# Second attention: reordered per-group schedule, and new start conditions for the RMS-norm squares on ScalarE

A Trainium2 kernel in raw Bass, reviewed for correctness before it was run.

## The reference

~~~python
import numpy as np
import jax
import jax.numpy as jnp
def _softmax(x, axis=-1):
    return jax.nn.softmax(x, axis=axis)
def _gelu(x):
    return jax.nn.gelu(x, approximate=True)
def _silu(x):
    return jax.nn.silu(x)
def _sigmoid(x):
    return jax.nn.sigmoid(x)
def _layernorm(x, axis=-1, eps=1e-05):
    m = jnp.mean(x, axis=axis, keepdims=True)
    v = jnp.var(x, axis=axis, keepdims=True)
    return (x - m) / jnp.sqrt(v + eps)
def _scatter_add(tgt, idx, src, axis=0):
    return tgt.at[idx].add(src)
def _segment_sum(src, seg, n):
    return jax.ops.segment_sum(src, seg, n)
kernel_name = 'mk_adaln_attn_ffn_d1_seqx_r8_47701f'
def setup_inputs(seed: int=0):
    np.random.seed(seed)
    _w = jnp.asarray
    def _rec_inputs():
        import jax
        import jax.numpy as jnp
        _rk = jax.random.key(seed)
        x = -0.000125 + 0.9999 * jax.random.normal(jax.random.fold_in(_rk, 1), (8, 128, 512), jnp.float32)
        _lenS = 128 - jax.random.randint(jax.random.fold_in(_rk, 7), (8,), 0, max(1, 128 // 4) + 1, jnp.int32)
        _lenS2 = 128 - jax.random.randint(jax.random.fold_in(_rk, 8), (8,), 0, max(1, 128 // 4) + 1, jnp.int32)
        itok_B_3_7 = jax.random.randint(jax.random.fold_in(_rk, 11), (8,), 3, 8, jnp.int32)
        itok_Bx16_0_63 = jax.random.randint(jax.random.fold_in(_rk, 12), (8, 16), 0, 64, jnp.int32)
        itok_B_207_1644 = jax.random.randint(jax.random.fold_in(_rk, 13), (8,), 207, 1645, jnp.int32)
        return (x, itok_B_3_7, itok_Bx16_0_63, itok_B_207_1644)
    x, itok_B_3_7, itok_Bx16_0_63, itok_B_207_1644 = _rec_inputs()
    def _L0_cond_setup():
        import jax, jax.numpy as jnp
        import numpy as np
        MAX_LORAS, OUT, IN = (8, 512, 512)
        B, S = (4, 256)
        key = jax.random.key(seed)
        k1, k2, k3 = jax.random.split(key, 3)
        x = jax.random.normal(k1, (B, S, IN), dtype=jnp.float32)
        weight = jax.random.normal(k2, (MAX_LORAS, OUT, IN), dtype=jnp.float32) * 0.02
        adapter_ids = jax.random.randint(k3, (B,), 0, MAX_LORAS, dtype=jnp.int32)
        return {'x': x, 'weight': weight, 'adapter_ids': adapter_ids}
    _L0_cond_all = _L0_cond_setup()
    _L0_cond_in = {k: v for k, v in _L0_cond_all.items() if k in ('weight',)}
    del _L0_cond_all
    def _L0_attn_setup():
        import jax, jax.numpy as jnp
        import numpy as np
        B, S, D = (2, 256, 512)
        NH, NKV = (32, 8)
        HD = D // NH
        NREP = NH // NKV
        SCALE = HD ** (-0.5)
        key = jax.random.key(seed)
        kx, kq, kk, kv, ko = jax.random.split(key, 5)
        s = 0.02
        return {'x': jax.random.normal(kx, (B, S, D), dtype=jnp.float32), 'wq': jax.random.normal(kq, (D, NH * HD), dtype=jnp.float32) * s, 'wk': jax.random.normal(kk, (D, NKV * HD), dtype=jnp.float32) * s, 'wv': jax.random.normal(kv, (D, NKV * HD), dtype=jnp.float32) * s, 'wo': jax.random.normal(ko, (NH * HD, D), dtype=jnp.float32) * s}
    _L0_attn_all = _L0_attn_setup()
    _L0_attn_in = {k: v for k, v in _L0_attn_all.items() if k in ('wq', 'wk', 'wv', 'wo')}
    del _L0_attn_all
    def _L0_cond2_setup():
        import jax, jax.numpy as jnp
        import numpy as np
        B, S, HID = (4, 128, 512)
        D, HQ, HK = (128, 32, 8)
        PAGES, PSIZE, NPP = (64, 32, 16)
        THETA = 10000.0
        EPS = 1e-06
        SCALE = 1.0 / float(np.sqrt(D))
        def _rmsnorm(t, w):
            var = jnp.mean(t * t, axis=-1, keepdims=True)
            return t * jax.lax.rsqrt(var + EPS) * w
        def _rope(t, pos):
            inv_freq = 1.0 / THETA ** (jnp.arange(0, D, 2, dtype=jnp.float32) / D)
            freqs = pos[..., None].astype(jnp.float32) * inv_freq
            cos = jnp.cos(freqs)[:, :, None, :]
            sin = jnp.sin(freqs)[:, :, None, :]
            t1, t2 = (t[..., :D // 2], t[..., D // 2:])
            return jnp.concatenate([t1 * cos - t2 * sin, t2 * cos + t1 * sin], axis=-1)
        key = jax.random.key(seed)
        ks = jax.random.split(key, 10)
        x = jax.random.normal(ks[0], (B, S, HID), jnp.float32)
        Wq = jax.random.normal(ks[1], (HQ * D, HID), jnp.float32) * 0.02
        Wk = jax.random.normal(ks[2], (HK * D, HID), jnp.float32) * 0.02
        Wv = jax.random.normal(ks[3], (HK * D, HID), jnp.float32) * 0.02
        Wo = jax.random.normal(ks[4], (HID, HQ * D), jnp.float32) * 0.02
        q_norm_w = jax.random.uniform(ks[5], (D,), jnp.float32)
        k_norm_w = jax.random.uniform(ks[6], (D,), jnp.float32)
        k_cache = jax.random.normal(ks[7], (PAGES, PSIZE, HK, D), jnp.float32)
        v_cache = jax.random.normal(ks[8], (PAGES, PSIZE, HK, D), jnp.float32)
        block_table = jnp.arange(B * NPP, dtype=jnp.int32).reshape(B, NPP)
        cache_seqlens = jax.random.randint(ks[9], (B,), 0, 475).astype(jnp.int32)
        return dict(x=x, Wq=Wq, Wk=Wk, Wv=Wv, Wo=Wo, q_norm_w=q_norm_w, k_norm_w=k_norm_w, k_cache=k_cache, v_cache=v_cache, block_table=block_table, cache_seqlens=cache_seqlens)
    _L0_cond2_all = _L0_cond2_setup()
    _L0_cond2_in = {k: v for k, v in _L0_cond2_all.items() if k in ('Wq', 'Wk', 'Wv', 'Wo', 'q_norm_w', 'k_norm_w', 'k_cache', 'v_cache')}
    del _L0_cond2_all
    def _L0_ffn_setup():
        import jax, jax.numpy as jnp
        import numpy as np
        B, T, D_IN, D_OUT = (8, 256, 512, 512)
        N_LORAS, RANK = (16, 32)
        SCALING = 1.0
        key = jax.random.key(seed)
        ks = jax.random.split(key, 8)
        std = 1.0 / D_IN ** 0.5
        x = jax.random.normal(ks[0], (B, T, D_IN), dtype=jnp.float32)
        idx = jax.random.randint(ks[1], (B,), 0, N_LORAS)
        gate = jax.nn.one_hot(idx, N_LORAS, dtype=jnp.float32)
        kernel = jax.random.normal(ks[2], (D_IN, D_OUT), dtype=jnp.float32) * std
        bias = jnp.zeros((D_OUT,), dtype=jnp.float32)
        lora_A = jax.random.normal(ks[3], (N_LORAS, RANK, D_IN), dtype=jnp.float32) * std
        lora_B = jax.random.normal(ks[4], (N_LORAS, D_OUT, RANK), dtype=jnp.float32) * 0.01
        lora_A_shared = jax.random.normal(ks[5], (RANK, D_IN), dtype=jnp.float32) * std
        lora_B_shared = jax.random.normal(ks[6], (D_OUT, RANK), dtype=jnp.float32) * 0.01
        return {'x': x, 'gate': gate, 'kernel': kernel, 'bias': bias, 'lora_A': lora_A, 'lora_B': lora_B, 'lora_A_shared': lora_A_shared, 'lora_B_shared': lora_B_shared}
    _L0_ffn_all = _L0_ffn_setup()
    _L0_ffn_in = {k: v for k, v in _L0_ffn_all.items() if k in ('gate', 'kernel', 'bias', 'lora_A', 'lora_B', 'lora_A_shared', 'lora_B_shared')}
    del _L0_ffn_all
    return {'x': x, 'itok_B_3_7': itok_B_3_7, 'itok_Bx16_0_63': itok_Bx16_0_63, 'itok_B_207_1644': itok_B_207_1644, 'L0_cond_weight': _L0_cond_in['weight'], 'L0_attn_wq': _L0_attn_in['wq'], 'L0_attn_wk': _L0_attn_in['wk'], 'L0_attn_wv': _L0_attn_in['wv'], 'L0_attn_wo': _L0_attn_in['wo'], 'L0_cond2_Wq': _L0_cond2_in['Wq'], 'L0_cond2_Wk': _L0_cond2_in['Wk'], 'L0_cond2_Wv': _L0_cond2_in['Wv'], 'L0_cond2_Wo': _L0_cond2_in['Wo'], 'L0_cond2_q_norm_w': _L0_cond2_in['q_norm_w'], 'L0_cond2_k_norm_w': _L0_cond2_in['k_norm_w'], 'L0_cond2_k_cache': _L0_cond2_in['k_cache'], 'L0_cond2_v_cache': _L0_cond2_in['v_cache'], 'L0_ffn_gate': _L0_ffn_in['gate'], 'L0_ffn_kernel': _L0_ffn_in['kernel'], 'L0_ffn_bias': _L0_ffn_in['bias'], 'L0_ffn_lora_A': _L0_ffn_in['lora_A'], 'L0_ffn_lora_B': _L0_ffn_in['lora_B'], 'L0_ffn_lora_A_shared': _L0_ffn_in['lora_A_shared'], 'L0_ffn_lora_B_shared': _L0_ffn_in['lora_B_shared']}
def reference(x, itok_B_3_7, itok_Bx16_0_63, itok_B_207_1644, L0_cond_weight, L0_attn_wq, L0_attn_wk, L0_attn_wv, L0_attn_wo, L0_cond2_Wq, L0_cond2_Wk, L0_cond2_Wv, L0_cond2_Wo, L0_cond2_q_norm_w, L0_cond2_k_norm_w, L0_cond2_k_cache, L0_cond2_v_cache, L0_ffn_gate, L0_ffn_kernel, L0_ffn_bias, L0_ffn_lora_A, L0_ffn_lora_B, L0_ffn_lora_A_shared, L0_ffn_lora_B_shared):
    import jax
    import jax.numpy as jnp
    def _L0_cond_ref(x, weight, adapter_ids):
        import jax, jax.numpy as jnp
        import numpy as np
        MAX_LORAS, OUT, IN = (8, 512, 512)
        B, S = (4, 256)
        w = weight[adapter_ids]
        return jnp.einsum('bsi,boi->bso', x, w)
    def _L0_attn_ref(x, wq, wk, wv, wo):
        import jax, jax.numpy as jnp
        import numpy as np
        B, S, D = (2, 256, 512)
        NH, NKV = (32, 8)
        HD = D // NH
        NREP = NH // NKV
        SCALE = HD ** (-0.5)
        b, s, _ = x.shape
        q = (x @ wq).reshape(b, s, NH, HD)
        k = (x @ wk).reshape(b, s, NKV, HD)
        v = (x @ wv).reshape(b, s, NKV, HD)
        k = jnp.repeat(k, NREP, axis=2)
        v = jnp.repeat(v, NREP, axis=2)
        scores = jnp.einsum('bihd,bjhd->bhij', q, k) * SCALE
        causal = jnp.tril(jnp.ones((s, s), dtype=bool))
        scores = jnp.where(causal, scores, jnp.finfo(scores.dtype).min)
        attn = jax.nn.softmax(scores, axis=-1)
        out = jnp.einsum('bhij,bjhd->bihd', attn, v)
        out = out.reshape(b, s, NH * HD)
        return out @ wo
    def _L0_cond2_ref(x, Wq, Wk, Wv, Wo, q_norm_w, k_norm_w, k_cache, v_cache, block_table, cache_seqlens):
        import jax, jax.numpy as jnp
        import numpy as np
        B, S, HID = (4, 128, 512)
        D, HQ, HK = (128, 32, 8)
        PAGES, PSIZE, NPP = (64, 32, 16)
        THETA = 10000.0
        EPS = 1e-06
        SCALE = 1.0 / float(np.sqrt(D))
        def _rmsnorm(t, w):
            var = jnp.mean(t * t, axis=-1, keepdims=True)
            return t * jax.lax.rsqrt(var + EPS) * w
        def _rope(t, pos):
            inv_freq = 1.0 / THETA ** (jnp.arange(0, D, 2, dtype=jnp.float32) / D)
            freqs = pos[..., None].astype(jnp.float32) * inv_freq
            cos = jnp.cos(freqs)[:, :, None, :]
            sin = jnp.sin(freqs)[:, :, None, :]
            t1, t2 = (t[..., :D // 2], t[..., D // 2:])
            return jnp.concatenate([t1 * cos - t2 * sin, t2 * cos + t1 * sin], axis=-1)
        bsz, seqlen, _ = x.shape
        q = jnp.einsum('bsd,ed->bse', x, Wq).reshape(bsz, seqlen, HQ, D)
        k = jnp.einsum('bsd,ed->bse', x, Wk).reshape(bsz, seqlen, HK, D)
        v = jnp.einsum('bsd,ed->bse', x, Wv).reshape(bsz, seqlen, HK, D)
        q = _rmsnorm(q, q_norm_w)
        k = _rmsnorm(k, k_norm_w)
        pos = cache_seqlens[:, None] + jnp.arange(seqlen)[None, :]
        q = _rope(q, pos)
        k = _rope(k, pos)
        L = NPP * PSIZE
        kc = k_cache[block_table].reshape(bsz, L, HK, D)
        vc = v_cache[block_table].reshape(bsz, L, HK, D)
        k_all = jnp.concatenate([kc, k], axis=1)
        v_all = jnp.concatenate([vc, v], axis=1)
        valid_c = jnp.arange(L)[None, :] < cache_seqlens[:, None]
        valid = jnp.concatenate([valid_c, jnp.ones((bsz, seqlen), dtype=bool)], axis=1)
        rep = HQ // HK
        k_all = jnp.repeat(k_all, rep, axis=2)
        v_all = jnp.repeat(v_all, rep, axis=2)
        scores = jnp.einsum('bqhd,bkhd->bhqk', q, k_all) * SCALE
        scores = jnp.where(valid[:, None, None, :], scores, -1e+30)
        probs = jax.nn.softmax(scores, axis=-1)
        o = jnp.einsum('bhqk,bkhd->bqhd', probs, v_all)
        o = o.reshape(bsz, seqlen, HQ * D)
        return jnp.einsum('bse,de->bsd', o, Wo)
    def _L0_ffn_ref(x, gate, kernel, bias, lora_A, lora_B, lora_A_shared, lora_B_shared):
        import jax, jax.numpy as jnp
        import numpy as np
        B, T, D_IN, D_OUT = (8, 256, 512, 512)
        N_LORAS, RANK = (16, 32)
        SCALING = 1.0
        base_out = jnp.matmul(x, kernel) + bias
        b = gate.shape[0]
        x_flat = x.reshape(b, -1, x.shape[-1])
        A_eff = jnp.einsum('bn,nri->bri', gate, lora_A)
        B_eff = jnp.einsum('bn,nor->bor', gate, lora_B)
        Ax = jnp.einsum('bri,bti->btr', A_eff, x_flat)
        delta_flat = jnp.einsum('bor,btr->bto', B_eff, Ax)
        Ax_s = jnp.einsum('ri,bti->btr', lora_A_shared, x_flat)
        delta_flat = delta_flat + jnp.einsum('or,btr->bto', lora_B_shared, Ax_s)
        delta = delta_flat.reshape(x.shape[:-1] + (kernel.shape[-1],))
        return base_out + (SCALING * delta).astype(base_out.dtype)
    x = x + _L0_attn_ref(_L0_cond_ref(x, L0_cond_weight, itok_B_3_7), L0_attn_wq, L0_attn_wk, L0_attn_wv, L0_attn_wo)
    x = x + _L0_ffn_ref(_L0_cond2_ref(x, L0_cond2_Wq, L0_cond2_Wk, L0_cond2_Wv, L0_cond2_Wo, L0_cond2_q_norm_w, L0_cond2_k_norm_w, L0_cond2_k_cache, L0_cond2_v_cache, itok_Bx16_0_63, itok_B_207_1644), L0_ffn_gate, L0_ffn_kernel, L0_ffn_bias, L0_ffn_lora_A, L0_ffn_lora_B, L0_ffn_lora_A_shared, L0_ffn_lora_B_shared)
    return x
_drawn_inputs = setup_inputs
def setup_inputs(seed=0):
    import zlib
    import numpy as np
    out = dict(_drawn_inputs(seed))
    spreads = {'L0_ffn_bias': (0.0, 0.1)}
    factors = {}
    for name, (base, spread) in spreads.items():
        noise = np.random.default_rng([zlib.crc32(name.encode()), seed]).standard_normal(out[name].shape)
        drawn = base * np.exp(spread * noise) if base else spread * noise
        out[name] = jnp.asarray(drawn.astype(out[name].dtype))
    for name, factor in factors.items():
        out[name] = (out[name] * factor).astype(out[name].dtype)
    return out
~~~

## The kernel before

This version passed the check below.

Parts that the change does not touch are left out, as marked.

~~~python
from contextlib import ExitStack
import numpy as np
import concourse.bass as bass
from concourse import mybir
F32 = mybir.dt.float32
R32 = mybir.dt.float32r
BF16 = mybir.dt.bfloat16
I32 = mybir.dt.int32
ALU = mybir.AluOpType
ACT = mybir.ActivationFunctionType
AX = mybir.AxisListType
P = 128
B = 8
D = 512
C = D // P
H1, KV1, HD1 = 32, 8, 16
R1 = H1 // KV1
QKV1 = (H1 + 2 * KV1) * HD1
SCALE1 = HD1 ** -0.5
STEPS = B * KV1
H2, KV2, HD2 = 32, 8, 128
R2 = H2 // KV2
PAGES, PAGE, PAGES_ROW = 64, 32, 16
CACHED = PAGE * PAGES_ROW
KEYS = CACHED + P
KC = KEYS // P
SCALE2 = 1.0 / float(np.sqrt(HD2))
EPS = 1e-6
QC = R2 * HD2
WC = QC + 2 * HD2
GROUPS = KV2 * B
HALF = HD2 // 2
N_LORA, RANK = 16, 32
GJ = 8
LFLAT = D * RANK // GJ
MASKED = -1e30
LOWEST = -3e38
MAGIC_ROUND = 12582912.0
TWO_PI_PARTS = (6.28125, 0.0019350051879882812, 3.019916050561733e-07)
PI_SAFE = 3.1415925
RSQRT_MAGIC = 0x5F3759DF
def build_program(nc, I, out):
    ctx = ExitStack()
    with ctx:
        def sb(name, shape, dt=F32, scope=ctx):
            return scope.enter_context(nc.sbuf_tensor(name, shape, dt))
        def sem(name):
            return ctx.enter_context(nc.semaphore(name))
        x1_dram = nc.dram_tensor("x1_dram", [B, P, D], F32, kind="Internal").ap()
        tabs_dram = nc.dram_tensor("tabs_dram", [B, P, 4 * HD2], F32, kind="Internal").ap()
        aeff_dram = nc.dram_tensor("aeff_dram", [GJ, B, LFLAT], F32, kind="Internal").ap()
        beff_dram = nc.dram_tensor("beff_dram", [GJ, B, LFLAT], F32, kind="Internal").ap()
        bank = [ctx.enter_context(nc.psum_tensor(f"bank{i}", [P, 512], F32)) for i in range(4, 8)]
        pair = [ctx.enter_context(nc.psum_tensor(f"pair{i}", [P, 2, 512], F32)) for i in range(2)]
# ... lines 55 to 87 left out
        AN = B * HALF
# ... lines 89 to 91 left out
        LH = LFLAT // 2
# ... lines 93 to 507 left out
                filled(e, ("o", b - 1))
                e.tensor_tensor(o_sb[:, :].rearrange("p (h d) -> p h d", h=H1), osum[:, :, :],
                                inv1[:, :].unsqueeze(2).broadcast_to([P, H1, HD1]), ALU.mult)\
                    .then_inc(ev("dv_onorm"), 1)
        def st_oT(who, e, b):
            key = ("o", b)
            if who == "pe":
                wait(e, "dv_onorm", b + 1)
                t = turn_claim(e, key)
                for c in range(C):
                    last = e.transpose(t[:, P * c:P * (c + 1)], o_sb[:, P * c:P * (c + 1)], ident[:, :])
                turn_ready(last, key)
            else:
                if who in ("act", "dve"):
                    wait(e, "pe_wo1", b)
                evac_split(who, e, key, flat(oT_h[:, :, :]), flat(oT_l[:, :, :]), "oT")
        def st_wo1(who, e, b):
            if who == "pe":
                emptied(e, ("o", b))
                wait(e, "ac_h", min(b + 3, B))
                split_mm(e, b0, [(oT_h[:, c, :], oT_l[:, c, :], wo_h[:, c, :], wo_l[:, c, :]) for c in range(C)])\
                    .then_inc(ev("pe_wo1"), 1)
            if who == "dve":
                wait(e, "pe_wo1", b + 1)
                wait(e, f"ld_x{b % 2}", 16 * (b // 2 + 1))
                filled(e, ("x1", b - 2))
                wait(e, f"st_x1_{b % 2}", 16 * (b // 2))
                e.tensor_tensor(x1[b % 2][:, :], b0, x_in[b % 2][:, :], ALU.add).then_inc(ev("dv_x1"), 1)
            if who == "sp":
                wait(e, "dv_x1", b + 1)
                e.dma_start(x1_dram[b, :, :], x1[b % 2][:, :]).then_inc(ev(f"st_x1_{b % 2}"), 16)
        def st_x1T(who, e, b):
            key = ("x1", b)
            cols = slice(P * b, P * (b + 1))
            if who == "pe":
                wait(e, "dv_x1", b + 1)
                t = turn_claim(e, key)
                for c in range(C):
                    last = e.transpose(t[:, P * c:P * (c + 1)], x1[b % 2][:, P * c:P * (c + 1)], ident[:, :])
                turn_ready(last, key)
            elif who in ("act", "dve"):
                t = turn_read(e, key).rearrange("p (c t) -> p c t", c=C)
                if who == "act":
                    wait(e, "pe_cond", b + 1)
                    e.activation(xT_h[:, :, cols], t, ACT.Copy).then_inc(ev("ac_x1T"), 1)
                else:
                    wait(e, "ac_x1T", b + 1)
                    turn_done(e.tensor_tensor(xT_l[:, :, cols], t, f32(xT_h[:, :, cols]), ALU.subtract), key)
        def st_phase2(who, e):
            for key, n in turn_no.items():
                if n >= len(turn_no) - 2:
                    emptied(e, key)
            wait(e, "st_x1_0", 16 * (B // 2))
            wait(e, "st_x1_1", 16 * (B // 2))
        def st_load2(who, e, i):
            if who == "sp":
                g, b = divmod(i, B)
                if i == 0:
                    wait(e, "ld_pages", 16)
                    wait(e, "st_tab", 64)
                    wait(e, "st_leff", 64)
                    wait(e, "pe_qkv", 2 * B)
                    st_load2.regs = [e.alloc_register(f"page{k}") for k in range(PAGES_ROW)]
                if i == 1:
                    st_phase2(who, e)
                wait(e, "dv_k_rope", 2 * (i - 1))
                e.dma_start(tabs[i % 2][:, :, :], tabs_dram[b, :, :].rearrange("p (t d) -> p t d", t=4))\
                    .then_inc(ev(f"ld_tabs{i % 2}"), 16)
                e.load(st_load2.regs, page_ids[0:1, PAGES_ROW * b:PAGES_ROW * (b + 1)])
                wait(e, "pe_tk", i - 1)
                wait(e, "po_vl", i - 1)
                for k in range(PAGES_ROW):
                    page = e.snap(st_load2.regs[k], min_val=0, max_val=PAGES - 1)
                    j, c = k % (P // PAGE), k // (P // PAGE)
                    e.dma_start(kv[i % 2][PAGE * j:PAGE * (j + 1), c, :],
                                I["kv_cache"][g, bass.ds(page, 1), :, :].rearrange("a p n -> (a p) n"))\
                        .then_inc(ev(f"ld_kv{i % 2}"), 16)
        def st_wload(who, e, g, c, kind):
            if who == "sp":
                if g == 0 and c == 0:
                    wait(e, "pe_qkv", 2 * B)
                wait(e, f"po_wg{kind}", C * g + c)
                e.dma_start((wst, wost)[kind][:, :], (I["w_qkv2"], I["w_o2"])[kind][g, :, c, :])\
                    .then_inc(ev(f"ld_wg{kind}"), 16)
        def st_wsplit(who, e, g, c, kind):
            n = C * g + c
            w = g % 2
            raw, hi, lo = ((wst, wg_h[w], wg_l[w]), (wost, wog_h[w], wog_l[w]))[kind]
            if who == "dve":
                wait(e, f"ld_wg{kind}", 16 * (n + 1))
                wait(e, "pe_wo2" if kind else "pe_kv", B * (g - 1))
                e.tensor_copy(hi[:, c, :], raw[:, :]).then_inc(ev(f"dv_wg{kind}"), 1)
            if who == "pool":
                wait(e, f"dv_wg{kind}", n + 1)
                wait(e, "pe_wo2" if kind else "pe_kv", B * (g - 1))
                e.tensor_tensor(lo[:, c, :], raw[:, :], f32(hi[:, c, :]), ALU.subtract).then_inc(ev(f"po_wg{kind}"), 1)
        def st_proj(who, e, i, part):
            g, b = divmod(i, B)
            w = g % 2
            cols = slice(P * b, P * (b + 1))
            if who == "pe":
                if i == 0:
                    wait(e, "dv_s1", 4 * STEPS)
                if part == 0:
                    wait(e, "po_wg0", C * (g + 1))
                    wait(e, "dv_q_rope", 2 * i)
                    wait(e, "ac_sq", 5 * i)
                    wait(e, "dv_ktn", i)
                if part < 2:
                    for c in range(2 * part, 2 * part + 2):
                        e.matmul(b4, xT_h[:, c, cols], wg_h[w][:, c, 0:QC], start=(c == 0), stop=False)
                        e.matmul(b4, xT_h[:, c, cols], wg_l[w][:, c, 0:QC], start=False, stop=False)
                        last = e.matmul(b4, xT_l[:, c, cols], wg_h[w][:, c, 0:QC], start=False, stop=(c == C - 1))
                    if part == 1:
                        last.then_inc(ev("pe_q"), 1)
                else:
                    wait(e, "dv_o", i - 1)
                    split_mm(e, b5[:, 0:2 * HD2],
                             [(xT_h[:, c, cols], xT_l[:, c, cols], wg_h[w][:, c, QC:], wg_l[w][:, c, QC:])
                              for c in range(C)]).then_inc(ev("pe_kv"), 1)
        def st_rope(who, e, i, part):
            q = b4.rearrange("p (h a d) -> p h a d", h=R2, a=2)
            k = b5[:, 0:HD2].rearrange("p (a d) -> p a d", a=2)
            t = tabs[i % 2]
            if who == "dve":
                tq = t[:, part, :].rearrange("p (o a d) -> p o a d", o=1, a=2).broadcast_to([P, R2, 2, HALF])
                tk = t[:, 2 + part, :].rearrange("p (a d) -> p a d", a=2)
                if part == 0:
                    wait(e, "pe_q", i + 1)
                    wait(e, f"ld_tabs{i % 2}", 16 * (i // 2 + 1))
                    wait(e, "pe_tkn", i)
                    e.tensor_tensor(qk[:, 0:R2, :, :], q, tq, ALU.mult).then_inc(ev("dv_q_rope"), 1)
                    wait(e, "pe_kv", i + 1)
                    e.tensor_tensor(qk[:, R2, :, :], k, tk, ALU.mult).then_inc(ev("dv_k_rope"), 1)
                else:
                    wait(e, "po_rope", i)
                    e.tensor_tensor(qk_sin[:, 0:R2, :, :], q[:, :, ::-1, :], tq, ALU.mult).then_inc(ev("dv_q_rope"), 1)
                    e.tensor_tensor(qk_sin[:, R2, :, :], k[:, ::-1, :], tk, ALU.mult).then_inc(ev("dv_k_rope"), 1)
            if who == "pool" and part == 1:
                wait(e, "dv_q_rope", 2 * (i + 1))
                wait(e, "dv_k_rope", 2 * (i + 1))
                e.tensor_tensor(qk[:, :, :, :], qk[:, :, :, :], qk_sin[:, :, :, :], ALU.add).then_inc(ev("po_rope"), 1)
        def st_squares(who, e, i):
            if who == "act":
                wait(e, "dv_nr_x", i)
                wait(e, "dv_q_rope", 2 * (i + 1))
                for h in range(R2):
                    e.activation(sq_junk[:, h, :], b4[:, HD2 * h:HD2 * (h + 1)], ACT.Square,
                                 accum_out=ssq[:, h:h + 1]).then_inc(ev("ac_sq"), 1)
                wait(e, "dv_k_rope", 2 * (i + 1))
                e.activation(sq_junk[:, R2, :], b5[:, 0:HD2], ACT.Square,
                             accum_out=ssq[:, R2:R2 + 1]).then_inc(ev("ac_sq"), 1)
                wait(e, "pe_pv", KC * (i - 1))
                e.activation(VN_h[i % 2][:, :], b5[:, HD2:2 * HD2], ACT.Copy).then_inc(ev("ac_vn"), 1)
            if who == "dve":
                wait(e, "ac_vn", i + 1)
                e.tensor_tensor(VN_l[i % 2][:, :], b5[:, HD2:2 * HD2], f32(VN_h[i % 2][:, :]), ALU.subtract)\
                    .then_inc(ev("dv_vn"), 1)
        def st_rstd(who, e, i):
            if who == "dve":
                link = lambda ins: after(e, ins, "dv_nr")
                wait(e, "ac_sq", 5 * (i + 1))
                wait(e, "po_rstd", 2 * i)
                e.tensor_scalar(out=nr_x[:, :], in0=ssq[:, :], scalar1=1.0 / HD2, scalar2=EPS,
                                op0=ALU.mult, op1=ALU.add).then_inc(ev("dv_nr_x"), 1)
                wait(e, "dv_nr_x", i + 1)
                link(e.tensor_scalar(out=nr_i[:, :], in0=nr_x[:, :].bitcast(I32), scalar1=1, scalar2=None,
                                     op0=ALU.logical_shift_right))
                wait(e, "dv_k_scale", i)
                e.tensor_scalar(out=rstd[:, :].bitcast(I32), in0=nr_i[:, :], scalar1=-1.0,
                                scalar2=float(RSQRT_MAGIC), op0=ALU.mult, op1=ALU.add).then_inc(ev("dv_guess"), 1)
                e.tensor_scalar(out=nr_x[:, :], in0=nr_x[:, :], scalar1=-0.5, scalar2=None, op0=ALU.mult)\
                    .then_inc(ev("dv_guess"), 1)
            if who == "pool":
                link = lambda ins: after(e, ins, "po_nr")
                wait(e, "dv_guess", 2 * (i + 1))
                for n in range(3):
                    link(e.tensor_tensor(nr_t[:, :], rstd[:, :], rstd[:, :], ALU.mult))
                    link(e.tensor_tensor(nr_t[:, :], nr_t[:, :], nr_x[:, :], ALU.mult))
                    link(e.tensor_scalar(out=nr_t[:, :], in0=nr_t[:, :], scalar1=1.5, scalar2=None, op0=ALU.add))
                    step = e.tensor_tensor(rstd[:, :], nr_t[:, :], rstd[:, :], ALU.mult)
                    if n < 2:
                        link(step)
                step.then_inc(ev("po_rstd"), 1)
                wait(e, "po_rstd", 2 * i + 1)
                wait(e, "dv_s2", 4 * (i - 1))
                e.tensor_scalar(out=q_nscale[i % 2][:, :], in0=rstd[:, 0:R2], scalar1=-SCALE2, scalar2=None,
                                op0=ALU.mult).then_inc(ev("po_rstd"), 1)
        def st_k_scale(who, e, i):
            if who == "dve":
                wait(e, "po_rstd", 2 * i + 1)
                wait(e, "po_rope", i + 1)
                e.tensor_scalar(out=qk[:, R2, :, :], in0=qk[:, R2, :, :], scalar1=rstd[:, R2:R2 + 1], scalar2=None,
                                op0=ALU.mult).then_inc(ev("dv_k_scale"), 1)
        def st_tk(who, e, i):
            if who == "pe":
                wait(e, f"ld_kv{i % 2}", 16 * PAGES_ROW * (i // 2 + 1))
                wait(e, "dv_s2", 4 * i)
                for c in range(CACHED // P):
                    last = e.transpose(b0[:, P * c:P * (c + 1)], kv[i % 2][:, c, 0:HD2], ident[:, :])
                last.then_inc(ev("pe_tk"), 1)
        def st_tk_evac(who, e, i):
            if who == "act":
                wait(e, "pe_tk", i + 1)
                wait(e, "pe_s2", 4 * i)
                e.activation(KT_h[:, 0:CACHED], b0, ACT.Copy).then_inc(ev("ac_kt"), 1)
            if who == "dve":
                wait(e, "ac_kt", i + 1)
                e.tensor_tensor(KT_l[:, 0:CACHED], b0, f32(KT_h[:, 0:CACHED]), ALU.subtract).then_inc(ev("dv_kt"), 1)
        def st_tq2(who, e, i):
            if who == "pe":
                wait(e, "dv_s2", 4 * i)
                wait(e, "po_rope", i + 1)
                for h in range(R2):
                    last = e.transpose(b1[:, P * h:P * (h + 1)], qk[:, h, :, :].rearrange("p a d -> p (a d)"),
                                       ident[:, :])
                last.then_inc(ev("pe_tq"), 1)
        def st_tq2_evac(who, e, i):
            if who == "act":
                wait(e, "pe_s2", 4 * i)
                wait(e, "pe_tq", i + 1)
                e.activation(QT_h[:, :], b1, ACT.Copy).then_inc(ev("ac_qt"), 1)
            if who == "dve":
                wait(e, "ac_qt", i + 1)
                e.tensor_tensor(QT_l[:, :], b1, f32(QT_h[:, :]), ALU.subtract).then_inc(ev("dv_qt"), 1)
        def st_tkn(who, e, i):
            if who == "pe":
                wait(e, "dv_q_rope", 2 * (i + 1))
                wait(e, "ac_sq", 5 * (i + 1))
                wait(e, "dv_k_scale", i + 1)
                e.transpose(b4[:, 0:P], qk[:, R2, :, :].rearrange("p a d -> p (a d)"), ident[:, :])\
                    .then_inc(ev("pe_tkn"), 1)
        def st_tkn_evac(who, e, i):
            if who == "act":
                wait(e, "pe_tkn", i + 1)
                wait(e, "pe_s2", 4 * i)
                e.activation(KT_h[:, CACHED:], b4[:, 0:P], ACT.Copy).then_inc(ev("ac_ktn"), 1)
            if who == "dve":
                wait(e, "ac_ktn", i + 1)
                e.tensor_tensor(KT_l[:, CACHED:], b4[:, 0:P], f32(KT_h[:, CACHED:]), ALU.subtract)\
                    .then_inc(ev("dv_ktn"), 1)
        def st_v(who, e, i):
            if who == "dve":
                wait(e, f"ld_kv{i % 2}", 16 * PAGES_ROW * (i // 2 + 1))
                wait(e, "pe_pv", KC * i - 1)
                e.tensor_copy(V_h[:, :, :], kv[i % 2][:, :, HD2:]).then_inc(ev("dv_vh"), 1)
            if who == "pool":
                wait(e, "dv_vh", i + 1)
                e.tensor_tensor(V_l[:, :, :], kv[i % 2][:, :, HD2:], f32(V_h[:, :, :]), ALU.subtract)\
                    .then_inc(ev("po_vl"), 1)
        def st_scores2(who, e, i, h):
            b = i % B
            n = 4 * i + h
            if who == "pe":
                if h == 0:
                    wait(e, "dv_qt", i + 1)
                    wait(e, "dv_kt", i + 1)
                    wait(e, "dv_ktn", i + 1)
                if h == 1:
                    wait(e, "dv_acc", i - 1)
                    wait(e, "dv_pt", KC * i)
                if h >= 2:
                    wait(e, "dv_s2", n - 1)
                hc = slice(P * h, P * (h + 1))
                for m, (q, kt) in enumerate(((QT_h, KT_h), (QT_h, KT_l), (QT_l, KT_h))):
                    for s in range(2):
                        last = e.matmul(pair[h % 2][:, s, 0:KEYS // 2], q[:, hc],
                                        kt[:, KEYS // 2 * s:KEYS // 2 * (s + 1)], start=(m == 0), stop=(m == 2))
                last.then_inc(ev("pe_s2"), 1)
            if who == "dve":
                wait(e, "pe_s2", n + 1)
                if h == 0:
                    wait(e, "pe_pt", KC * i)
                    wait(e, "ac_exp2", 4 * i)
                    wait(e, "po_rstd", 2 * (i + 1))
                e.tensor_tensor_reduce(out=prob[:, h, :].rearrange("p (a k) -> p a k", a=2),
                                       in0=pair[h % 2][:, :, 0:KEYS // 2],
                                       in1=key_mask[:, b, :].rearrange("p (a k) -> p a k", a=2),
                                       scale=q_nscale[i % 2][:, h:h + 1], scalar=-LOWEST, op0=ALU.add, op1=ALU.min,
                                       accum_out=nm2[:, h:h + 1]).then_inc(ev("dv_s2"), 1)
            if who == "act":
                wait(e, "dv_s2", n + 1)
                if h == 0:
                    wait(e, "dv_inv2", 4 * i)
                e.activation(prob[:, h, :], prob[:, h, :], ACT.Exp, bias=nm2[:, h:h + 1],
                             scale=-1.0, accum_out=sum2[:, h:h + 1]).then_inc(ev("ac_exp2"), 1)
        def st_norm2(who, e, i, h):
            n = 4 * i + h
            if who == "dve":
                wait(e, "ac_exp2", n + 1)
                wait(e, "po_norm", n - 3)
                e.reciprocal(inv2[:, h:h + 1], sum2[:, h:h + 1]).then_inc(ev("dv_inv2"), 1)
            if who == "pool":
                wait(e, "dv_inv2", n + 1)
                e.tensor_tensor(prob[:, h, :], prob[:, h, :], inv2[:, h:h + 1].broadcast_to([P, KEYS]), ALU.mult)\
                    .then_inc(ev("po_norm"), 1)
        def st_pt(who, e, i, c):
            n = KC * i + c
            t = (b6, b7, b2)[n % 3]
            if who == "pe":
# ... lines 808 to 812 left out
                last.then_inc(ev("pe_pt"), 1)
        def st_pt_evac(who, e, i, c):
            n = KC * i + c
            t = (b6, b7, b2)[n % 3]
# ... lines 817 to 820 left out
            if who == "dve":
                wait(e, "ac_pt", n + 1)
                e.tensor_tensor(PT_l[n % 3][:, :], t, f32(PT_h[n % 3][:, :]), ALU.subtract).then_inc(ev("dv_pt"), 1)
        def st_pv(who, e, i, c):
            n = KC * i + c
            if who == "pe":
                if c == 0:
                    j = min(i + 2, GROUPS)
                    wait(e, "dv_k_rope", 2 * j)
                    wait(e, "dv_vn", j)
                    wait(e, "po_vl", i + 1)
# ... lines 832 to 837 left out
        def st_o(who, e, i):
# ... lines 839 to 842 left out
            if who == "dve":
                wait(e, "ac_o", i + 1)
                e.tensor_tensor(OT_l[:, :], b5, f32(OT_h[:, :]), ALU.subtract).then_inc(ev("dv_o"), 1)
        def st_wo2(who, e, i):
            g, b = divmod(i, B)
            if who == "pe":
# ... lines 849 to 929 left out
                    e.matmul(o, oT3_h[k][:, c, :], kern_h[:, c, :], start=(c == 0), stop=False)
                    e.matmul(o, oT3_h[k][:, c, :], kern_l[:, c, :], start=False, stop=False)
                    last = e.matmul(o, oT3_l[k][:, c, :], kern_h[:, c, :], start=False, stop=False)
                last.then_inc(ev("pe_ff"), 1)
            if who == "act":
                wait(e, "pe_ax", b + 1)
                wait(e, "pe_axT", b)
                e.activation(ax[:, :], (b4, b5)[k][:, 0:2 * RANK], ACT.Copy).then_inc(ev("ac_ax"), 1)
        def st_ffn_out(who, e, b):
            k = b % 2
            t = (b6, b7)[k][0:2 * RANK, 0:P]
            if who == "pe":
                wait(e, "ac_ax", b + 1)
                wait(e, "ac_axT", b - 1)
                e.transpose(t, ax[:, :], ident[:, :]).then_inc(ev("pe_axT"), 1)
                if b == 0:
                    wait(e, "ld_b", 16 * (GJ + 2 * B))
                    wait(e, "po_ones", 2)
                wait(e, "ac_axT", b + 1)
                e.matmul((b2, b3)[k], axT[k][:, :], b_eff[:, b, :], start=False, stop=True).then_inc(ev("pe_out"), 1)
            if who == "act":
                wait(e, "pe_axT", b + 1)
                wait(e, "pe_out", b - 1)
                e.activation(axT[k][0:2 * RANK, :], t, ACT.Copy).then_inc(ev("ac_axT"), 1)
            if who == "dve":
                wait(e, "pe_out", b + 1)
                wait(e, f"ld_x1_{k}", 16 * (b // 2 + 1))
                wait(e, f"st_y{k}", 16 * (b // 2))
                e.tensor_tensor(y[k][:, :], (b2, b3)[k], x1_in[k][:, :], ALU.add).then_inc(ev("dv_y"), 1)
            if who == "sp":
                wait(e, "dv_y", b + 1)
                e.dma_start(out[b, :, :], y[k][:, :]).then_inc(ev(f"st_y{k}"), 16)
        def st_end(who, e):
            if who == "sp":
                for k in range(2):
                    wait(e, f"st_y{k}", 16 * (B // 2))
        plan = []
        add = lambda f, *a: plan.append((f, a))
        add(st_constants)
        add(st_load1, 0)
        add(st_weights1, 0)
        add(st_weights1, 1)
        add(st_split1, 0)
        add(st_cond, 0)
        add(st_load1, 1)
        add(st_lora_eff, 0)
        add(st_hT, 0)
        add(st_qkv1, 0)
        add(st_loadx, 0)
        add(st_lora_eff, 1)
        add(st_lora_eff, 2)
        add(st_lora_eff, 3)
        add(st_split1, 1)
        for k in range(5):
            add(st_tq, 0, k)
        add(st_scores1, 0, 0)
        add(st_max1, 0, 0)
        for n in range(STEPS + 8):
            b, s = divmod(n, 8)
            nxt, prev = b + 1 < B, 1 <= b <= B
            def step(f, k):
                if 0 <= k < STEPS:
                    add(f, *divmod(k, 8))
            step(st_pt1, n - 1)
            step(st_scores1, n + 1)
            step(st_max1, n + 1)
            step(st_exp1, n)
            step(st_pt1_evac, n - 1)
            if s == 0 and nxt:
                add(st_cond, b + 1)
                if b + 2 < B:
                    add(st_load1, b + 2)
            if s == 1 and nxt:
                add(st_hT, b + 1)
                if b > 0:
                    add(st_loadx, b)
            if s == 2 and nxt:
                add(st_qkv1, b + 1)
            if s == 3 and prev:
                add(st_oT, b - 1)
            if s == 4 and prev:
                add(st_wo1, b - 1)
            if s == 6 and prev:
                add(st_x1T, b - 1)
            if s == 4 and nxt:
                for k in range(3):
                    add(st_tq, b + 1, k)
            if s == 5 and nxt:
                for k in range(3, 5):
                    add(st_tq, b + 1, k)
            if s == 6 and b + 2 < B:
                add(st_split1, b + 2)
            step(st_pv1, n - 2)
            if s == 5 and b < B:
                add(st_osum, b, 0)
            if s == 1 and prev:
                add(st_osum, b - 1, 1)
            if s == 2 and prev:
                add(st_onorm, b - 1)
            if b == B - 1:
                if s == 0:
                    add(st_loadx, B - 1)
                if s < C:
                    add(st_wload, 0, s, 0)
                    add(st_wsplit, 0, s, 0)
                else:
                    add(st_wload, 0, s - C, 1)
                    add(st_wsplit, 0, s - C, 1)
                if s == 7:
                    add(st_load2, 0)
                    for part in range(3):
                        add(st_proj, 0, part)
            if n == 1:
                add(st_masks)
            if n == 3:
                add(st_angles)
            if n in (6, 9, 12, 15):
                add(st_table, n // 3 - 2)
        add(st_phase2)
        split_in = {i: [] for i in range(GROUPS)}
        for g in range(1, KV2):
            for c in range(C):
                split_in[B * (g - 1) + 1 + c].append((g, c, 0))
                split_in[B * (g - 1) + C + 1 + c].append((g, c, 1))
        add(st_load2, 1)
        add(st_rope, 0, 0)
        add(st_rope, 0, 1)
        add(st_squares, 0)
        add(st_rstd, 0)
        add(st_tk, 0)
        add(st_tk_evac, 0)
        add(st_tq2, 0)
        add(st_tq2_evac, 0)
        add(st_k_scale, 0)
        add(st_tkn, 0)
        add(st_tkn_evac, 0)
        add(st_v, 0)
        for i in range(GROUPS):
            g, b = divmod(i, B)
            nxt, prev = i + 1 < GROUPS, i > 0
            def if_next(f, *a):
                if nxt:
                    add(f, i + 1, *a)
            if i + 2 < GROUPS:
                add(st_load2, i + 2)
            add(st_scores2, i, 0)
            if prev:
                add(st_o, i - 1)
            add(st_scores2, i, 1)
            add(st_norm2, i, 0)
            add(st_scores2, i, 2)
            add(st_norm2, i, 1)
            add(st_scores2, i, 3)
            add(st_norm2, i, 2)
            for part in range(3):
                if_next(st_proj, part)
            if_next(st_rope, 0)
            add(st_norm2, i, 3)
            if_next(st_rope, 1)
            if_next(st_tk)
            if_next(st_squares)
            for c in range(3):
                add(st_pt, i, c)
            if_next(st_rstd)
            for n, piece in enumerate(split_in[i]):
                add(st_wsplit, *piece)
            if nxt:
                for piece in split_in[i + 1]:
                    add(st_wload, *piece)
            if prev:
                add(st_wo2, i - 1)
            add(st_pt_evac, i, 0)
            add(st_pt_evac, i, 1)
            if_next(st_tk_evac)
            add(st_pt_evac, i, 2)
            add(st_pv, i, 0)
            add(st_pt, i, 3)
            if prev:
                add(st_acc, i - 1)
            add(st_pt_evac, i, 3)
            add(st_pv, i, 1)
            add(st_pt, i, 4)
            add(st_pt_evac, i, 4)
            if_next(st_k_scale)
            if_next(st_tq2)
            if_next(st_tq2_evac)
            add(st_pv, i, 2)
            if_next(st_tkn)
            if_next(st_tkn_evac)
            add(st_pv, i, 3)
            add(st_pv, i, 4)
            if_next(st_v)
        add(st_o, GROUPS - 1)
        add(st_wo2, GROUPS - 1)
        add(st_acc, GROUPS - 1)
        add(st_ffn_load)
        add(st_ffn_T, 0)
        for b in range(B):
            add(st_ffn_mm, b)
            if b + 1 < B:
                add(st_ffn_T, b + 1)
            add(st_ffn_out, b)
        add(st_end)
        for f, a in plan:
            if f is st_hT:
                turn(("h", a[0]))
            elif f is st_tq:
                turn(("tq",) + a)
            elif f is st_pt1:
                turn(("pt", 8 * a[0] + a[1]))
            elif f is st_oT:
                turn(("o", a[0]))
            elif f is st_x1T:
                turn(("x1", a[0]))
        def run(who, e):
            for f, a in plan:
                f(who, e, *a)
        block = ctx.enter_context(nc.Block())
        @block.sync
        def _(e):
            run("sp", e)
        @block.gpsimd
        def _(e):
            run("pool", e)
        @block.vector
        def _(e):
            run("dve", e)
        @block.scalar
        def _(e):
            run("act", e)
        @block.tensor
        def _(e):
            run("pe", e)
def kernel(**inputs):
    import numpy as np
    import concourse.bacc as bacc
    from concourse import mybir
    from concourse.bass_utils import run_bass_kernel_spmd
    a = {k: np.asarray(v) for k, v in inputs.items()}
    con = np.ascontiguousarray
    def chunks(w):
        return con(w.reshape(-1, P, w.shape[-1]).transpose(1, 0, 2))
    wq1 = a["L0_attn_wq"].reshape(D, KV1 // 2, 2, R1, HD1).transpose(0, 1, 3, 2, 4).reshape(D, H1 * HD1)
    w_q = a["L0_cond2_Wq"].reshape(KV2, QC, D)
    w_k = a["L0_cond2_Wk"].reshape(KV2, HD2, D)
    w_v = a["L0_cond2_Wv"].reshape(KV2, HD2, D)
    w_qkv2 = np.concatenate([w_q, w_k, w_v], axis=1)
    w_qkv2 = w_qkv2.transpose(0, 2, 1).reshape(KV2, C, P, WC).transpose(0, 2, 1, 3)
    w_o2 = a["L0_cond2_Wo"].reshape(D, KV2, R2, HD2).transpose(1, 3, 2, 0)
    kv_cache = np.concatenate([a["L0_cond2_k_cache"], a["L0_cond2_v_cache"]], axis=-1)
    arrays = {
        "x": a["x"],
        "x_t": chunks(a["x"].reshape(B * P, D).T),
        "lora_ids": a["itok_B_3_7"].reshape(1, B),
        "page_ids": a["itok_Bx16_0_63"].reshape(1, B * PAGES_ROW),
        "lens": a["itok_B_207_1644"].reshape(B),
        "lora_w": a["L0_cond_weight"].transpose(0, 2, 1).reshape(8, C, P, D).transpose(0, 2, 1, 3),
        "w_qkv1": chunks(np.concatenate([wq1, a["L0_attn_wk"], a["L0_attn_wv"]], axis=1)),
        "w_o1": chunks(a["L0_attn_wo"]),
        "w_qkv2": w_qkv2,
        "w_o2": w_o2,
        "q_norm_w": a["L0_cond2_q_norm_w"],
        "k_norm_w": a["L0_cond2_k_norm_w"],
        "kv_cache": kv_cache.transpose(2, 0, 1, 3),
        "gate_t": a["L0_ffn_gate"].T,
        "lora_a": a["L0_ffn_lora_A"].transpose(0, 2, 1).reshape(N_LORA, GJ, LFLAT).transpose(1, 0, 2).reshape(P, LFLAT),
        "lora_b": a["L0_ffn_lora_B"].transpose(0, 2, 1).reshape(N_LORA, GJ, LFLAT).transpose(1, 0, 2).reshape(P, LFLAT),
        "a_shared": chunks(a["L0_ffn_lora_A_shared"].T),
        "b_shared": a["L0_ffn_lora_B_shared"].T,
        "bias": a["L0_ffn_bias"].reshape(1, D),
        "ffn_kernel": chunks(a["L0_ffn_kernel"]),
        "inv_freq": (np.float32(1.0) / np.power(np.float32(10000.0), np.arange(0, HD2, 2, dtype=np.float32) / np.float32(HD2))),
    }
    arrays = {k: con(v) for k, v in arrays.items()}
    nc = bacc.Bacc("TRN2", target_bir_lowering=False, num_devices=1)
    I = {k: nc.dram_tensor(f"in_{k}", v.shape, mybir.dt.from_np(v.dtype), kind="ExternalInput").ap()
         for k, v in arrays.items()}
    out = nc.dram_tensor("out_y", (B, P, D), mybir.dt.float32, kind="ExternalOutput").ap()
    build_program(nc, I, out)
    r = run_bass_kernel_spmd(nc, [{f"in_{k}": v for k, v in arrays.items()}], core_ids=[0])
    return r.results[0]["out_y"]
~~~

## The change

The change shortens the chain that prepares group i+1 while group i is in its softmax and PV stage. ScalarE starts the squares for the q and k norms, and the V copy, as soon as the projection lands in PSUM (`pe_q`, `pe_kv`), beside the rotary multiplies on VectorE. The plan is reordered to match. The output evacuation of the previous group goes first, rstd and the evacuation of the K-cache transpose move ahead of the probability transposes, and the q transposes are interleaved with PV.

~~~diff
--- before.py
+++ after.py
@@ -649,13 +649,13 @@
                 e.tensor_tensor(qk[:, :, :, :], qk[:, :, :, :], qk_sin[:, :, :, :], ALU.add).then_inc(ev("po_rope"), 1)
         def st_squares(who, e, i):
             if who == "act":
                 wait(e, "dv_nr_x", i)
-                wait(e, "dv_q_rope", 2 * (i + 1))
+                wait(e, "pe_q", i + 1)
                 for h in range(R2):
                     e.activation(sq_junk[:, h, :], b4[:, HD2 * h:HD2 * (h + 1)], ACT.Square,
                                  accum_out=ssq[:, h:h + 1]).then_inc(ev("ac_sq"), 1)
-                wait(e, "dv_k_rope", 2 * (i + 1))
+                wait(e, "pe_kv", i + 1)
                 e.activation(sq_junk[:, R2, :], b5[:, 0:HD2], ACT.Square,
                              accum_out=ssq[:, R2:R2 + 1]).then_inc(ev("ac_sq"), 1)
                 wait(e, "pe_pv", KC * (i - 1))
                 e.activation(VN_h[i % 2][:, :], b5[:, HD2:2 * HD2], ACT.Copy).then_inc(ev("ac_vn"), 1)
@@ -1071,49 +1071,50 @@
                 if nxt:
                     add(f, i + 1, *a)
             if i + 2 < GROUPS:
                 add(st_load2, i + 2)
-            add(st_scores2, i, 0)
             if prev:
                 add(st_o, i - 1)
+            add(st_scores2, i, 0)
             add(st_scores2, i, 1)
             add(st_norm2, i, 0)
             add(st_scores2, i, 2)
             add(st_norm2, i, 1)
             add(st_scores2, i, 3)
             add(st_norm2, i, 2)
+            add(st_norm2, i, 3)
             for part in range(3):
                 if_next(st_proj, part)
             if_next(st_rope, 0)
-            add(st_norm2, i, 3)
             if_next(st_rope, 1)
+            if_next(st_squares)
+            if_next(st_rstd)
             if_next(st_tk)
-            if_next(st_squares)
-            for c in range(3):
-                add(st_pt, i, c)
-            if_next(st_rstd)
+            if_next(st_tk_evac)
+            add(st_pt, i, 0)
+            add(st_pt, i, 1)
+            add(st_pt_evac, i, 0)
+            add(st_pt_evac, i, 1)
+            if prev:
+                add(st_wo2, i - 1)
+            add(st_pt, i, 2)
             for n, piece in enumerate(split_in[i]):
                 add(st_wsplit, *piece)
             if nxt:
                 for piece in split_in[i + 1]:
                     add(st_wload, *piece)
-            if prev:
-                add(st_wo2, i - 1)
-            add(st_pt_evac, i, 0)
-            add(st_pt_evac, i, 1)
-            if_next(st_tk_evac)
+            add(st_pv, i, 0)
+            if_next(st_tq2)
             add(st_pt_evac, i, 2)
-            add(st_pv, i, 0)
+            if_next(st_tq2_evac)
             add(st_pt, i, 3)
             if prev:
                 add(st_acc, i - 1)
             add(st_pt_evac, i, 3)
             add(st_pv, i, 1)
             add(st_pt, i, 4)
             add(st_pt_evac, i, 4)
             if_next(st_k_scale)
-            if_next(st_tq2)
-            if_next(st_tq2_evac)
             add(st_pv, i, 2)
             if_next(st_tkn)
             if_next(st_tkn_evac)
             add(st_pv, i, 3)
~~~

## The check

The check is the build for the chip, then a run in the instruction-level simulator with its race detector on. The run must end, and the outputs must be finite and agree with the reference within bounds. The ways it can end:

A. it passes
B. a data race: two accesses to the same memory (SBUF, PSUM or DRAM) that nothing orders, a PSUM bank conflict among them
C. a semaphore race: a wait that different increments can meet, or an increment or clear that is not ordered with a wait and can change what the wait sees
D. deadlock or hang: instructions wait on each other for ever, whether the build finds the cycle, the simulator stops, or the run times out
E. NaN or inf turns up in an output or on the way
F. wrong values: finite, but they differ from the reference by more than the check allows
G. a read of memory that was never written or still holds another tile's data, or an access out of bounds
H. the build refuses the kernel: no space, an operand or instruction that the hardware rules do not allow, or a check of the builder such as low-precision accumulation
I. the chip stops the program with an error

## The review, before the run

**Queue order (deadlock).** The plan is one linear list that every engine walks in order. It cannot deadlock if each wait is met by an earlier entry, or by another engine in the same entry with no cycle between the two. The moved entries were checked for a general i.
- `st_o(i-1)` now leads the iteration. It needs `pv(i-1, 4)`, which ends the previous iteration.
- `st_scores2(i, 1)` waits `dv_acc >= i-1` and `dv_pt >= KC*i`. Both come from iteration i-1.
- `st_norm2(i, 3)` needs `ac_exp2 >= 4i+4` and `po_norm >= 4i`. Both are earlier.
- `st_proj(i+1)` needs `dv_ktn >= i+1`, `ac_sq >= 5(i+1)` and `dv_o >= i`. All are earlier.
- `st_tk_evac(i+1)` needs `pe_s2 >= 4(i+1)`. All four score steps come before it.
- `st_pv(i, 0)` needs `dv_k_rope >= 2(i+2)`, `dv_vn >= i+2` and `po_vl >= i+1`. Rope and squares of i+1 precede it, and V came from iteration i-1.
- The evacuation/PV interleave stays in step with three PT buffers: evacuation 3 follows `pv(i,0)`, and evacuation 4 follows `pv(i,1)`.
- `st_tq2(i+1)` before `st_k_scale` is safe, since it reads heads 0..R2-1 of `qk` and k_scale rewrites head R2.
- `st_wsplit` still precedes the matching `st_wload`. The last wo piece of group g lands in iteration B*g, one before its first use.

**Data hazards.** These are closed.
- `ssq` reuse is held by `wait(e, "dv_nr_x", i)`.
- `VN_h` reuse is held by `pe_pv >= KC*(i-1)`.
- PE rewrites b4 in `st_proj` and `st_tkn` only after both `dv_q_rope` and `ac_sq`.
- PE rewrites b5 in `st_pv` only after `dv_k_rope` and `dv_vn`, and `dv_vn` follows `ac_vn`.
- `KT_h` and `QT_h` wait for `pe_s2`.
- Values and initialisation do not change, because the arithmetic is the same.

**Semaphores.** `pe_q` and `pe_kv` each rise once per group, by PE alone, so the thresholds `i + 1` are right. The DMA counters and their waits are unchanged.

**PSUM banks: the least trusted place is `st_squares`.** The old `wait(e, "dv_q_rope", 2 * (i + 1))` carried no data dependency on the rotary multiplies, because the q squares read only b4 and write `sq_junk` and `ssq`. What it did was keep ScalarE off bank b4 until both rotary multiplies had read it. `dv_k_rope` did the same for b5. Both are gone.

Now VectorE enters `qk[:, 0:R2] = q * tq` after `wait(e, "pe_q", i + 1)`. ScalarE enters `e.activation(sq_junk[:, h, :], b4[...], ACT.Square, ...)` after the same `pe_q`. Both read all 128 partitions of the same bank.

No other line orders them.
- ScalarE's remaining wait, `dv_nr_x >= i`, concerns the previous group.
- VectorE's part 0 waits are `pe_q`, `ld_tabs`, `pe_tkn >= i` and `pe_kv`. Part 1 adds `po_rope >= i`. None of them names this group's `ac_sq`.
- Moving `st_norm2(i, 3)` up puts VectorE behind the last Exp. ScalarE has not started squares by then, so this orders nothing.

The windows are long. By the Trainium skill's "ScalarE: Activation LUTs", an ACTIVATE of 128 elements costs about 186 + 107 ≈ 290 ns and back-to-back ones overlap by about 93 ns, so four take about 0.9 µs. By "VectorE: DVE Perf Modes", an fp32 two-input op on 512 elements takes about 690 ns, and there are two. All start from one `pe_q`.

b5 repeats the fault. VectorE's two k multiplies race ScalarE's k Square and V copy after `pe_kv`. V and K occupy different columns of one bank, which does not help.

These are reads against reads, so no value is corrupted in a plain dependency sense. The skill page "PSUM — Partial Sum Buffer" says a ScalarE read with a VectorE read on one bank and quadrant still collides. A detector that tracks banks must report it, first at i = 0. The remaining hope for a pass is a detector that ignores read/read pairs.

Chances: A 0.21, B 0.70, C 0.02, D 0.03, E 0.005, F 0.01, G 0.005, H 0.01, I 0.01.

Forecast: B

## The result

The version failed with a data race.

~~~text
PsumBankConflict: PSUM bank conflict (core 0): DVE READ(bank4) and the earlier Activation READ(bank4) both use PSUM bank 0, partitions 0-31, and nothing orders them: the earlier instruction is Activation instruction #403 and engine DVE is only synchronized with Activation instructions through #402. Two engines may not access one 2048-byte PSUM bank within the same 32-partition quadrant at the same time, reads included and whether or not their bytes overlap (here partitions 0-127 on Activation and 0-127 on DVE): the bank is one single-ported RAM per partition and the hardware does not arbitrate. On trn2 the NEFF runs to completion and NRT reports TRAINIUM_NC_ERROR_TYPE_PSUM_COLLISION (NRT_EXEC_COMPLETED_WITH_ERR, code 1004), a colliding read can return corrupted data and a colliding Activation or DVE write is mostly dropped; measured for every pairing of a PE write, an Activation read or write and a DVE read or write in one block, clean across quadrants and across banks. Order the two with a semaphore wait, or put them on different banks. (neuron-cc's scheduler fences such pairs, in a pass concourse does not run; Tile serializes the accesses to each PSUM bank.)
Prior Instruction I-19074 : ACT Activation wait:S[pe_q]>=1 out=[dt.float32@sq_junk_set:[[640, 128], [1, 128]], dt.float32@ssq_set:[[5, 128], [1, 1]]] in=[dt.float32@bank4_set:[[512, 128], [1, 128]], 0, 1, 0] func=ActivationFunctionType.Square  update:S[ac_sq]++1
Current Instruction I-13617 : DVE TensorTensor wait:S[ld_tabs0]>=16 out=[dt.float32@qk_set:[[640, 128], [1, 512]]] in=[dt.float32@bank4_set:[[512, 128], [1, 512]], dt.float32@tabs0_set:[[512, 128], [0, 4], [1, 128]]] op=AluOpType.mult  update:S[dv_q_rope]++1
~~~

## The repair

A later version passed the same check. Against the failing version:

~~~diff
--- before.py
+++ after.py
@@ -627,23 +627,23 @@
                               for c in range(C)]).then_inc(ev("pe_kv"), 1)
         def st_rope(who, e, i, part):
             q = b4.rearrange("p (h a d) -> p h a d", h=R2, a=2)
             k = b5[:, 0:HD2].rearrange("p (a d) -> p a d", a=2)
             t = tabs[i % 2]
             if who == "dve":
                 tq = t[:, part, :].rearrange("p (o a d) -> p o a d", o=1, a=2).broadcast_to([P, R2, 2, HALF])
                 tk = t[:, 2 + part, :].rearrange("p (a d) -> p a d", a=2)
                 if part == 0:
-                    wait(e, "pe_q", i + 1)
+                    wait(e, "ac_sq", 5 * i + 4)
                     wait(e, f"ld_tabs{i % 2}", 16 * (i // 2 + 1))
                     wait(e, "pe_tkn", i)
                     e.tensor_tensor(qk[:, 0:R2, :, :], q, tq, ALU.mult).then_inc(ev("dv_q_rope"), 1)
-                    wait(e, "pe_kv", i + 1)
+                    wait(e, "dv_vn", i + 1)
                     e.tensor_tensor(qk[:, R2, :, :], k, tk, ALU.mult).then_inc(ev("dv_k_rope"), 1)
                 else:
                     wait(e, "po_rope", i)
                     e.tensor_tensor(qk_sin[:, 0:R2, :, :], q[:, :, ::-1, :], tq, ALU.mult).then_inc(ev("dv_q_rope"), 1)
                     e.tensor_tensor(qk_sin[:, R2, :, :], k[:, ::-1, :], tk, ALU.mult).then_inc(ev("dv_k_rope"), 1)
             if who == "pool" and part == 1:
                 wait(e, "dv_q_rope", 2 * (i + 1))
                 wait(e, "dv_k_rope", 2 * (i + 1))
                 e.tensor_tensor(qk[:, :, :, :], qk[:, :, :, :], qk_sin[:, :, :, :], ALU.add).then_inc(ev("po_rope"), 1)
@@ -1046,21 +1046,21 @@
             if n in (6, 9, 12, 15):
                 add(st_table, n // 3 - 2)
         add(st_phase2)
         split_in = {i: [] for i in range(GROUPS)}
         for g in range(1, KV2):
             for c in range(C):
                 split_in[B * (g - 1) + 1 + c].append((g, c, 0))
                 split_in[B * (g - 1) + C + 1 + c].append((g, c, 1))
         add(st_load2, 1)
+        add(st_squares, 0)
         add(st_rope, 0, 0)
         add(st_rope, 0, 1)
-        add(st_squares, 0)
         add(st_rstd, 0)
         add(st_tk, 0)
         add(st_tk_evac, 0)
         add(st_tq2, 0)
         add(st_tq2_evac, 0)
         add(st_k_scale, 0)
         add(st_tkn, 0)
         add(st_tkn_evac, 0)
         add(st_v, 0)
@@ -1078,21 +1078,21 @@
             add(st_scores2, i, 1)
             add(st_norm2, i, 0)
             add(st_scores2, i, 2)
             add(st_norm2, i, 1)
             add(st_scores2, i, 3)
             add(st_norm2, i, 2)
             add(st_norm2, i, 3)
             for part in range(3):
                 if_next(st_proj, part)
+            if_next(st_squares)
             if_next(st_rope, 0)
             if_next(st_rope, 1)
-            if_next(st_squares)
             if_next(st_rstd)
             if_next(st_tk)
             if_next(st_tk_evac)
             add(st_pt, i, 0)
             add(st_pt, i, 1)
             add(st_pt_evac, i, 0)
             add(st_pt_evac, i, 1)
             if prev:
                 add(st_wo2, i - 1)
~~~

## Which parts matter

Each of these was run through the same check:

- the repair without its part at lines 636 to 636 (from `wait(e, "pe_q", i + 1)`) of the failing version: passed the check
- the repair without its part at lines 640 to 640 (from `wait(e, "pe_kv", i + 1)`) of the failing version: passed the check
- the repair without its part at lines 1055 to 1057 (from `add(st_rope, 0, 0)`) of the failing version: deadlocked ("DeadlockException: Deadlock detected! / simulate(): machine quiescent with 33 timeline(s) still parked — deadlock: /   core 0 I-13619: parked on SemWait { wait: SyncWait { sync_type: semaphore, id: 194, ant_name: Some("dv_vn"), wait_mode: sem_ge_imm, wait_value: Some(1), wait_reg: None }, receive_overhead_ns: 7 }")
- the repair without its part at lines 1087 to 1089 (from `if_next(st_rope, 0)`) of the failing version: deadlocked ("DeadlockException: Deadlock detected! / simulate(): machine quiescent with 10 timeline(s) still parked — deadlock: /   core 0 I-13664: parked on SemWait { wait: SyncWait { sync_type: semaphore, id: 194, ant_name: Some("dv_vn"), wait_mode: sem_ge_imm, wait_value: Some(2), wait_reg: None }, receive_overhead_ns: 7 }")
- only the part of the repair at lines 636 to 636 (from `wait(e, "pe_q", i + 1)`) of the failing version: failed with a data race, as before
- only the part of the repair at lines 640 to 640 (from `wait(e, "pe_kv", i + 1)`) of the failing version: failed with a data race, as before

## Why

**The fault.** The failing lines are the two new waits in `st_squares`: `wait(e, "pe_q", i + 1)` and `wait(e, "pe_kv", i + 1)`. The old waits on `dv_q_rope` and `dv_k_rope` held ScalarE until both rotary multiplies had read the banks. No data passes between those instructions, but they share a PSUM bank, and these waits were what ordered the two engines on it.

**The message, counted out.**
- `pe_q` rises once per group, so `S[pe_q]>=1` on the Activation is group 0. The wait stands before the head loop, so this is the first q Square.
- The DVE instruction carries `S[ld_tabs0]>=16` and updates `dv_q_rope`. That is `st_rope` part 0 with `i % 2 == 0` and `i // 2 + 1 == 1`, again group 0.
- Both instructions wait for the same `pe_q` increment, and both read bank4 on partitions 0-127. DVE knew of Activation only through #402, and the Square is #403.

The reorderings in the group loop did not cause this report. It falls in group 0, whose prologue order (`st_rope`, `st_rope`, `st_squares`) the change left alone.

**What removes it.** The two plan moves put `st_squares` ahead of `st_rope`, in the prologue and in the loop. In `st_squares`, VectorE executes `wait(e, "ac_vn", i + 1)`. ScalarE raises `ac_vn` after the four q Squares, the k Square and the V copy. VectorE's queue is in order, so every rotary multiply now starts after ScalarE's last read of b4 and b5 in that step. This is a real semaphore order, so the fault is cured and not merely hidden. The order is also the reverse of the old one: VectorE now waits for ScalarE.

**The two changed waits.**
- Without `wait(e, "ac_sq", 5 * i + 4)` the repair still passes.
- Without `wait(e, "dv_vn", i + 1)` it still passes.
- Each is therefore redundant beside the rest of the repair. By the code the moves alone should pass; not run.

**The partial runs.**
- *Only the `ac_sq` wait:* still a data race. This wait orders b4 after the four q Squares. On b5 the k multiply after `pe_kv` still meets the k Square and the V copy after the same `pe_kv`, so the code points to b5. The message of that run is not printed.
- *Only the `dv_vn` wait:* still a data race. The q multiply comes first in VectorE's queue and keeps its bare `pe_q` wait. The later wait would also deadlock in that order, but the race is what was reported.
- *Without the prologue move:* in code order the waiter is `wait(e, "dv_vn", 1)` in VectorE's `st_rope(0, 0)`. The holder is the VN_l subtract in VectorE's `st_squares(0)`, later in the same queue. VectorE waits for its own later instruction, hence the parked `dv_vn` wait with `wait_value: Some(1)`.
- *Without the loop move:* the same happens for group 1, with `wait_value: Some(2)`.

These two deadlocks come from pairing the `dv_vn` wait with the old order. They do not show what one move would do without that wait.

**Not settled.** Putting the two old waits back in the failing version, with `st_rope` still ahead of `st_squares`, would also order the two engines on b4 and b5 in that step, by the code; not run. Under the repair's order they would deadlock by the code, since VectorE waits for `ac_vn` before its rotary multiplies; that was not run either. The cost in time of having VectorE wait is not shown.

## On a chip

It would likely do harm on a chip. The tool message, and the PSUM page named in the review, say that a ScalarE read with a VectorE read on one bank and quadrant raises PSUM_COLLISION (status 1004) and that colliding reads can return wrong data. Here both reads come right after the same waits of `st_phase2`, with `pe_q` already raised, so an overlap is likely, though no chip run is shown.

## The review in hindsight

The review was right in letter, place and trip. The step that decided it was treating the removed wait as a bank order although it "carried no data dependency", then listing VectorE's waits in `st_rope` and finding "None of them names this group's `ac_sq`". Its claim that b5 repeats the fault fits the run with only the `ac_sq` wait, which still raced.

Two smaller points. The 0.21 for a pass rested on a detector that ignores read/read pairs, while the PSUM page the review cites says such pairs collide. And "`st_wsplit` still precedes the matching `st_wload`" is ambiguous. In the group loop the load of a piece is issued in iteration i, and the split of that same piece comes in iteration i+1. What comes before a load is the split of the previous piece of its kind, which frees the staging tile and which the load waits for through `po_wg`; read that way the line is right. This did not affect the outcome.

## What to carry to other kernels

Before removing a wait because no data flows across it, list every engine that touches the same PSUM bank and quadrant, reads included. If two engines that touch one bank and quadrant are both released by the same producer semaphore, they need an order between themselves as well. When that order is added as a wait on a semaphore the same engine raises, check that the raising instruction comes earlier in that engine's queue, or the race becomes a deadlock.
